# A change to a kernel

A Trainium2 kernel in raw Bass for eight cores. Each change is traced through the code before it is run; then its result is given, and at the end why.

## The inputs

From the reference program:

~~~python
kernel_name = 'mk_sandwich_d1_jaxref_1024_6cb6ac'
def setup_inputs(seed: int = 0):
    np.random.seed(seed)
    _w = jnp.asarray
    def _L0_attn_setup():
        import jax, jax.numpy as jnp
        import numpy as np
        EMB, HEADS, HIDDEN = (1024, 16, 64)
        BS, N = (2, 2048)
        key = jax.random.key(seed)
        ks = jax.random.split(key, 7)
        s_in = 1.0 / np.sqrt(EMB)
        s_u = 1.0 / np.sqrt(HEADS * HIDDEN)
        return {'x': jax.random.normal(ks[0], (BS, N, EMB), dtype=jnp.float32), 'w_q': jax.random.uniform(ks[1], (EMB, HEADS * HIDDEN), jnp.float32, -s_in, s_in), 'w_k': jax.random.uniform(ks[2], (EMB, HEADS * HIDDEN), jnp.float32, -s_in, s_in), 'w_v': jax.random.uniform(ks[3], (EMB, HEADS * HIDDEN), jnp.float32, -s_in, s_in), 'w_u': jax.random.uniform(ks[4], (HEADS * HIDDEN, EMB), jnp.float32, -s_u, s_u), 'b_u': jax.random.uniform(ks[5], (EMB,), jnp.float32, -s_u, s_u)}
    _L0_attn_in = _L0_attn_setup()
    def _L0_ffn_setup():
        import jax, jax.numpy as jnp
        import numpy as np
        from jax import lax
        T, B, I, M, O = (256, 64, 1024, 1024, 1024)
        def _xavier(key, shape):
            fan_out, fan_in = shape
            limit = float(np.sqrt(6.0 / (fan_in + fan_out)))
            return jax.random.uniform(key, shape, jnp.float32, -limit, limit)
        key = jax.random.key(seed)
        ks = jax.random.split(key, 9)
        x = jax.random.normal(ks[0], (T, B, I), jnp.float32)
        return {'x': x, 'wf': _xavier(ks[1], (M, I)), 'uf': _xavier(ks[2], (M, M)), 'bf': jnp.zeros((M,), jnp.float32), 'wi': _xavier(ks[3], (M, I)), 'ui': _xavier(ks[4], (M, M)), 'bi': jnp.zeros((M,), jnp.float32), 'wc': _xavier(ks[5], (M, I)), 'uc': _xavier(ks[6], (M, M)), 'bc': jnp.zeros((M,), jnp.float32), 'wo': _xavier(ks[7], (O, I)), 'uo': _xavier(ks[8], (O, M)), 'bo': jnp.zeros((O,), jnp.float32), 'in_c': jnp.zeros((M,), jnp.float32)}
    _L0_ffn_in = _L0_ffn_setup()
    _d = {
        "L0_attn_x": _L0_attn_in["x"],
        "L0_attn_w_q": _L0_attn_in["w_q"],
        "L0_attn_w_k": _L0_attn_in["w_k"],
        "L0_attn_w_v": _L0_attn_in["w_v"],
        "L0_attn_w_u": _L0_attn_in["w_u"],
        "L0_attn_b_u": _L0_attn_in["b_u"],
        "L0_ffn_wf": _L0_ffn_in["wf"],
        "L0_ffn_uf": _L0_ffn_in["uf"],
        "L0_ffn_bf": _L0_ffn_in["bf"],
        "L0_ffn_wi": _L0_ffn_in["wi"],
        "L0_ffn_ui": _L0_ffn_in["ui"],
        "L0_ffn_bi": _L0_ffn_in["bi"],
        "L0_ffn_wc": _L0_ffn_in["wc"],
        "L0_ffn_uc": _L0_ffn_in["uc"],
        "L0_ffn_bc": _L0_ffn_in["bc"],
        "L0_ffn_wo": _L0_ffn_in["wo"],
        "L0_ffn_uo": _L0_ffn_in["uo"],
        "L0_ffn_bo": _L0_ffn_in["bo"],
        "L0_ffn_in_c": _L0_ffn_in["in_c"],
    }
    _x0 = _d["L0_attn_x"]
    _d["L0_attn_x"] = jax.random.normal(jax.random.fold_in(jax.random.key(seed), 1), (16, 2048, 1024), dtype=_x0.dtype)
    del _x0
    return _d
~~~

## The kernel

This version passes the check below. Parts that the changes do not touch are left out, as marked.

~~~python
import numpy as np
import ml_dtypes
import concourse.bass as bass
import concourse.mybir as mybir
from concourse.bass_utils import run_bass_kernel_spmd
F32 = mybir.dt.float32
BF16 = mybir.dt.bfloat16
I32 = mybir.dt.int32
AF = mybir.ActivationFunctionType
ALU = mybir.AluOpType
NCORES = 8
SEQ = 2048
D = 1024
NB = 16
NT = 16
# ... lines 16 to 19 left out
KVS = 64 * NB
LAG = 2
NZ = 16 * NB
NEX = 3
U0 = KVS - 16
UGAP = 10
UPRE = 3
END = U0 + UGAP * UPRE + 6
NU = 2 * NT
NF = 8 * NT
NL2 = 4
FORDER = [15, 14, 13, 12] + list(range(12))
FGROUPS = [(4 * g, 4) for g in range(7)] + [(28, 2), (30, 2)]
FFN = ("wu", "wf", "wi", "wc", "uf", "ui", "uc", "uo", "wo")
def sub3(a, off, d1, d2):
    return bass.AP(a.tensor, a.offset + off, [[a.ap[0][0], a.ap[0][1]], d1, d2])
def build_program():
# ... lines 37 to 39 left out
    def din(name, shape, dt=F32):
        return nc.dram_tensor(name, shape, dt, kind="ExternalInput").ap()
# ... lines 42 to 47 stand in the diff
    wv_d = din("wv", [4, 128, 2048])
    bu_d = din("bu", [1, D])
    ffn_d = {n: din(n, [128, 8192]) for n in FFN}
    bgate_d = din("bgate", [128, 24])
    inc_d = din("in_c", [128, 8])
# ... lines 53 to 58 stand in the diff
    x1d = dint("x1d", [NT, NQ, D], F32)
    ln2 = dint("ln2", [NT, 128, 2048], BF16)
    top = [16512]
    def at(name, cols, dt, off=None, parts=128):
        size = cols * (2 if dt == BF16 else 4)
        if off is None:
            off = top[0]
            top[0] += (size + 31) // 32 * 32
        return nc.alloc_sbuf_tensor_at(name, [parts, cols], dt, offset=off, align_bytes=32).ap()
# ... lines 68 to 70 left out
    lnf = [at("lnf0", 16384, BF16)]
# ... lines 72 to 74 left out
    wb = [at(f"wb{i}", 6144, BF16) for i in range(2)]
    o_kf = here()
    kf = [at(f"kf{i}", 4096, BF16) for i in range(2)]
# ... lines 78 to 80 left out
    ex = [at(f"ex{i}", 1024, BF16) for i in range(NEX)]
    o_qb = here()
    qb = [at(f"qb{i}", 1024, BF16) for i in range(2)]
# ... lines 84 to 86 left out
    o_cuo = here()
    top[0] += 4096
    o_xs = here()
    xs = [at(f"xs{i}", 1024, F32) for i in range(4)]
    o_lnb = here()
    lnb = [at(f"lnb{i}", 1024, BF16) for i in range(4)]
    identb = at("identb", 128, BF16)
    ones1 = at("ones1", 128, BF16)
# ... lines 95 to 102 stand in the diff
    nw = [[at(f"nw{p}_{i}", 4, F32) for i in range(3)] for p in range(2)]
    ubn = [at(f"ubn{i}", 12, F32) for i in range(2)]
# ... lines 105 to 122 left out
    oft = [at(f"oft{i}", 2048, BF16, o_kf + 4096 * i) for i in range(2)]
    l2 = [at("l2_0", 2048, BF16, o_va), at("l2_1", 2048, BF16, o_va + 4096),
          at("l2_2", 2048, BF16, o_kf + 8192), at("l2_3", 2048, BF16, o_kf + 12288)]
    l2x = [at(f"l2x_{i}", 2048, BF16, o_va + 8320 + 4096 * i) for i in range(2)]
    cc = at("cc", 2048, F32, o_w + 16384)
# ... lines 128 to 133 stand in the diff
    bu_row = at("bu_row", 1024, BF16, o_lnb + 4096)
    bo_row = at("bo_row", 1024, BF16, o_lnb + 6144)
# ... lines 136 to 139 left out
    with ctx:
        E = ctx.enter_context
        def sem(name):
            return E(nc.semaphore(name))
# ... lines 144 to 164 stand in the diff
        s_k = sem("s_k")
        s_kev = sem("s_kev")
        s_v = sem("s_v")
        s_vev = sem("s_vev")
        s_s = sem("s_s")
        s_exp = sem("s_exp")
        s_msk = sem("s_msk")
        s_av = sem("s_av")
# ... lines 173 to 179 stand in the diff
        s_um = sem("s_um")
        s_lm = sem("s_lm")
        s_xsh = sem("s_xsh")
        s_x1 = sem("s_x1")
# ... lines 184 to 190 stand in the diff
        s_gg = sem("s_gg")
# ... lines 192 to 206 left out
        blk = E(nc.Block())
# ... lines 208 to 225 stand in the diff
                sp.dma_start(out=wb[u % 2], in_=wscr[u % 4]).then_inc(s_w[u % 2], 16)
            def store_nrm(a):
                b, n = divmod(a, 4)
                for blk in range(2):
                    sp.wait_ge(s_nrm, 2 * a + blk + 1)
                    sp.dma_start(out=ofd[b, 128 * blk:128 * (blk + 1), 256 * n:256 * (n + 1)],
                                 in_=nrm[a % 2][blk]).then_inc(s_nst[a % 2], 16)
            def load_ffn(name):
                sp.wait_ge(s_cf[name], 64)
                for h in range(2):
# ... lines 236 to 250 stand in the diff
                t, st = divmod(w, 2)
                sp.dma_start(out=xmt[w % 2], in_=xm[t, 128 * st:128 * (st + 1), :]
                             ).then_inc(s_xm[w % 2], 16)
            def u_stores(w):
                t, st = divmod(w, 2)
# ... lines 256 to 278 stand in the diff
                    sp.wait_ge(s_wo, 2 * (k - 7))
                sp.dma_start(out=l2f[k % 8], in_=ln2[FORDER[k]]).then_inc(s_fl[k % 8], 16)
            def load_x1(f):
                t, st = FORDER[f // 2], f % 2
                if f >= 8:
# ... lines 284 to 297 stand in the diff
                u = G // 16 + 1
                if i == 1 and 4 <= u < 64:
                    load_w(u)
                if i == 6 and u - 1 < 4:
# ... lines 302 to 316 stand in the diff
                    load_ffn("wu")
                    load_ffn("wf")
                if G == 64 * 15 + 3:
# ... lines 320 to 329 stand in the diff
                    sp.wait_ge(s_v, KVS)
                    load_ffn("uf")
                    load_ffn("ui")
# ... lines 333 to 339 stand in the diff
            for t in range(NT):
# ... lines 341 to 373 left out
        def _(gp):
            gp.memset(eps, EPS)
            gp.memset(identb, 0.0).then_inc(s_setup, 1)
            def cast_w(u):
                for k, src in enumerate((wk_d, wv_d, wq_d)):
                    gp.dma_start(out=wb[u % 2][:, 2048 * k:2048 * (k + 1)], in_=src[u]
                                 ).then_inc(s_wc[u % 2], 16)
            cast_w(0)
            gp.wait_ge(s_setup, 1)
            gp.affine_select(out=identb, in_=identb, compare_op=ALU.not_equal,
                             fill=1.0, base=0, pattern=[[-1, 128]], channel_multiplier=1
                             ).then_inc(s_setup, 1)
            gp.memset(ones1, 1.0).then_inc(s_setup, 1)
            for i in range(2):
                gp.memset(qb[i], 0.0)
            for i in range(NEX):
                ms = gp.memset(ex[i], 0.0)
            ms.then_inc(s_setup, 1)
# ... lines 392 to 418 stand in the diff
                    gp.wait_ge(s_v, 16 * (u - 1))
                    gp.wait_ge(s_wst[u % 2], 16)
                    cast_w(u)
                if i == 12 and 6 <= G // 16 < 6 + 4 * len(FFN):
                    name, h = FFN[(G // 16 - 6) // 4], (G // 16 - 6) % 4
                    gp.dma_start(out=ffnb[name][:, 2048 * h:2048 * (h + 1)],
# ... lines 425 to 437 stand in the diff
                    w = UPRE + 2 * t + (m >= 5)
                    if m in (2, 6) and w < NU:
                        apply_l2(w)
            for g, (f0, size) in enumerate(FGROUPS):
                gp.wait_ge(s_frs, g + 1)
                for k in range(size):
                    f = f0 + k
                    gp.wait_ge(s_x1r[f % 8], 16 * (f // 8 + 1))
                    gp.tensor_scalar(x1r[f % 8], x1r[f % 8], 1.0, unm[g % 2][:, k:k + 1],
                                     ALU.mult, ALU.add).then_inc(s_xn, 1)
        @blk.vector
        def _(ve):
            ndve = [0]
            def chain(inst):
                ndve[0] += 1
                inst.then_inc(s_dve, 1)
# ... lines 454 to 468 stand in the diff
                chain(ve.bn_stats(bn[:, 6:12], src[:, 512:1024]))
# ... lines 470 to 539 left out
            def normalize(a, blk):
                ve.wait_ge(s_av, 16 * a + (8 if blk == 0 else 16))
                if a >= 2:
                    ve.wait_ge(s_nst[a % 2], 32 * (a // 2))
                r = rec[a % 2][blk]
                chain(ve.reciprocal(sub3(r, 0, [1, 4], [1, 1]),
                                    sub3(PB, 512 * blk + 64, [65, 4], [1, 1])))
                chained()
                ve.tensor_tensor(sub3(nrm[a % 2][blk], 0, [64, 4], [1, 64]),
                                 sub3(PB, 512 * blk, [65, 4], [1, 64]),
                                 sub3(r, 0, [1, 4], [0, 64]), ALU.mult).then_inc(s_nrm, 1)
            def ln_all(z):
# ... lines 552 to 573 stand in the diff
                        ln_second(z)
                    if r == 2:
                        ln_mean(z)
                if G < KVS and G % 2 == 1:
                    k = G // 2
                    g4, hl = divmod(k % 8, 2)
# ... lines 580 to 607 stand in the diff
                    zero = sub3(mtab, 0, [64, 4], [1, 64])
# ... lines 609 to 612 left out
            ve.tensor_scalar(sub3(cb[0], 1792, [64, 4], [1, 64]), sub3(mtab, 0, [64, 4], [1, 64]),
                             0.0, incc[:, 7:8], ALU.mult, ALU.add).then_inc(s_c0, 1)
# ... lines 615 to 658 left out
        def _(sc):
            nact = [0]
# ... lines 661 to 670 stand in the diff
                sc.wait_ge(s_act, nact[0])
            def u_rs(w):
                p = w % 2
                sc.wait_ge(s_um, w + 1)
                small_chain(sc.activation(urs[p][:, 0:1], umv[0][:, 1:2], AF.Ln, bias=eps[:, 0:1]))
                small_chain(sc.activation(urs[p][:, 0:1], urs[p][:, 0:1], AF.Exp, scale=-0.5))
                sc.activation(unm[p][:, 0:1], negm[0], AF.Identity,
                              scale=urs[p][:, 0:1]).then_inc(s_urs, 1)
# ... lines 679 to 687 left out
            def shift_x(w):
                p = w % 2
                sc.wait_ge(s_xm[p], 16 * (w // 2 + 1))
                sc.wait_ge(s_urs, w + 1)
                sc.activation(xmt[p], xmt[p], AF.Identity,
                              bias=unm[p][:, 0:1]).then_inc(s_xsh, 1)
            def evac_q(u):
# ... lines 695 to 731 stand in the diff
                    n = 8 * t + m
# ... lines 733 to 738 stand in the diff
                    sc.activation(f, P[:, 0:256], AF.Sigmoid, bias=bgate[:, m:m + 1])
                    sc.activation(i, P[:, 256:512], AF.Sigmoid,
                                  bias=bgate[:, 8 + m:9 + m]).then_inc(s_gfa, 1)
                    sc.wait_ge(s_gg, n + 1)
# ... lines 743 to 746 left out
            for st in range(2):
                sc.wait_ge(s_cuo, st + 1)
                sc.copy(cuo[st], PT[2 + st]).then_inc(s_cuoe, 1)
            for f in range(NU):
                sc.wait_ge(s_wo, f + 1)
                if f >= 8:
                    sc.wait_ge(s_y, f - 7)
# ... lines 754 to 774 stand in the diff
                te.wait_ge(s_msk, A + 1)
                te.wait_ge(s_vev, A + 1)
                for blk in range(i // 8, 2):
                    if i == 0 and a > 0:
                        te.wait_ge(s_nrm, 2 * a - 1 + blk)
                    for hq in range(4):
                        q0 = 256 * hq + 128 * blk
                        mm = te.matmul(PB[:, 512 * blk + 65 * hq:512 * blk + 65 * (hq + 1)],
# ... lines 783 to 785 left out
                                       skip_group_check=True)
                mm.then_inc(s_av, 1)
            def k_half(G):
                u, i = divmod(G, 16)
                k, half = divmod(i, 2)
# ... lines 791 to 838 stand in the diff
                        te.wait_ge(s_vev, KVS)
# ... lines 840 to 845 stand in the diff
                                  oft[t % 2][:, 256 * dc + 128 * st:256 * dc + 128 * (st + 1)],
                                  W["wu"][:, 1024 * dc + 512 * j:1024 * dc + 512 * (j + 1)],
                                  start=(dc == 0), stop=False, skip_group_check=True)
                if dc1 == 8:
                    for j in range(2):
                        mm = te.matmul(PT[3][:, 512 * j:512 * (j + 1)], ones1[0:1, :],
                                       bu_row[0:1, 512 * j:512 * (j + 1)],
                                       start=False, stop=True, skip_group_check=True)
                    mm.then_inc(s_u, 1)
            def gate_x(n):
# ... lines 856 to 867 stand in the diff
                    te.wait_ge(s_gact, n - 2)
# ... lines 869 to 874 left out
            def gate_u(n):
                t, m = divmod(n, 8)
                P = PT[n % 3]
# ... lines 878 to 883 left out
                for gi, name in ((0, "uf"), (1, "ui"), (2, "uc")):
                    for jc in range(8):
                        mm = te.matmul(P[:, 256 * gi:256 * (gi + 1)],
                                       W[name][:, 1024 * jc + 128 * m:1024 * jc + 128 * (m + 1)],
                                       cb[t % 2][:, 256 * jc:256 * (jc + 1)],
                                       start=False, stop=(jc == 7), skip_group_check=True)
# ... lines 890 to 901 stand in the diff
                    v_tile(G)
                    if i == 13:
                        q_quad(G // 16)
                    if i == 14:
# ... lines 906 to 919 stand in the diff
            def wo_tile(f):
                k, st = divmod(f, 2)
# ... lines 922 to 971 left out
def keys_for_core(core):
    return (128 * np.arange(16)[:, None] + tile_order(core)[None, :]).reshape(-1)
# ... lines 974 to 983 left out
def by_quad(w):
    w = np.asarray(w)
    return np.ascontiguousarray(
        w.reshape(8, 128, 4, 256).transpose(2, 1, 0, 3).reshape(4, 128, 2048))
# ... lines 988 to 996 stand in the diff
        "wv": by_quad(w["L0_attn_w_v"]),
# ... lines 998 to 1019 left out
~~~

## The check

Each version is built for the chip and then run in the instruction-level simulator with its race detector on. The run must end, and the outputs must be finite and agree with the reference within bounds. A version can fail by a data race, a semaphore race, a deadlock, NaN or inf, wrong values, a read of memory that it has not written, or a refusal by the build. The simulator fills memory that was never written with NaN and refuses most reads of bytes that still belong to an earlier tile.

## Change 1, to the kernel above

~~~diff
--- before.py
+++ after.py
@@ -42,6 +42,7 @@
     def dint(name, shape, dt):
         return nc.dram_tensor(name, shape, dt, kind="Internal").ap()
     xg = din("xg", [NB, SEQ, D])
+    xt_d = din("xt", [NB, 16, 128, D])
     xm = din("xm", [NT, NQ, D])
     wq_d = din("wq", [4, 128, 2048])
     wk_d = din("wk", [4, 128, 2048])
@@ -53,6 +54,7 @@
     bo_d = din("bo", [1, D])
     masks_d = din("masks", [128, 256], BF16)
     y = nc.dram_tensor("y", [NT, NQ, D], F32, kind="ExternalOutput").ap()
+    mrd = dint("mrd", [NZ, 256], F32)
     wscr = dint("wscr", [4, 128, 6144], BF16)
     ffnb = {n: dint(n + "_b", [128, 8192], BF16) for n in FFN}
     ofd = dint("ofd", [NB, NQ, D], BF16)
@@ -95,8 +97,8 @@
     mtab = at("mtab", 256, BF16)
     bnb = [at(f"bnb{i}", 12, F32) for i in range(4)]
     mv = [at(f"mv{i}", 2, F32) for i in range(4)]
-    nm = [at(f"nm{i}", 1, F32) for i in range(4)]
-    rs = [at(f"rs{i}", 1, F32) for i in range(4)]
+    mr = [at(f"mr{i}", 2, F32) for i in range(4)]
+    bc = [at(f"bc{i}", 256, F32) for i in range(4)]
     eps = at("eps", 1, F32)
     bgate = at("bgate_sb", 24, F32)
     incc = at("incc_sb", 8, F32)
@@ -128,6 +130,8 @@
     gates = [[at(f"gt{i}_{k}", 256, F32, o_ex + 3072 * i + 1024 * k) for k in range(3)]
              for i in range(2)]
     tt = [at(f"tt{i}", 256, F32, o_qb + 1024 * i) for i in range(4)]
+    xt = [xs[3]] + [at(f"xt{i}", 1024, F32, o_lnb + 4096 * (i - 1)) for i in (1, 2)]
+    ofr = [at(f"ofr{i}", 1024, BF16, o_cuo + 2048 * i) for i in range(2)]
     xmt = xs[0:2]
     x1t = xs[2:4]
     l2b = lnb[0:2]
@@ -144,21 +148,37 @@
         PA = E(nc.psum_tensor("PA", [128, 2048], F32)).ap()
         PB = E(nc.psum_tensor("PB", [128, 2048], F32)).ap()
         PT = [PA[:, 0:1024], PA[:, 1024:2048], PB[:, 0:1024], PB[:, 1024:2048]]
-        KP = PB[:, 1024:1536]
-        VP = PB[:, 1536:1792]
+        SP2 = [PA[:, 0:512], PA[:, 512:1024]]
+        T0 = [PB[:, 512 * i:512 * (i + 1)].bitcast(BF16) for i in range(2)]
+        TO = PB[:, 1536:2048].bitcast(BF16)
+        TL = [PA[:, 1024:1536].bitcast(BF16), PB[:, 1024:1536].bitcast(BF16)]
+        KP = [PA[:, 1024:1536], PA[:, 1536:2048]]
+        VP = [PB[:, 1024:1280], PB[:, 1536:1792]]
+        def n_scores(A, pl):
+            a, i = divmod(A, 16)
+            return 24 * a + (2 * i + pl + 1 if i < 8 else 9 + i)
+        def k_bank(u, k):
+            return KP[(9 * u + (8 if k == 7 else k)) % 2]
+        def q_bank(u):
+            return KP[(9 * u + 7) % 2]
         s_setup = sem("s_setup")
         s_small = sem("s_small")
         s_brow = sem("s_brow")
         s_wst = [sem(f"s_wst{i}") for i in range(2)]
         s_wc = [sem(f"s_wc{i}") for i in range(2)]
         s_cf = {n: sem("s_cf_" + n) for n in FFN}
-        s_x = [sem(f"s_ldx{i}") for i in range(4)]
-        s_tr = [sem(f"s_tr{i}") for i in range(4)]
+        s_x = [sem(f"s_ldx{i}") for i in range(3)]
+        s_xt = [sem(f"s_ldxt{i}") for i in range(3)]
+        s_ms = [sem(f"s_ms{i}") for i in range(4)]
+        s_bc = [sem(f"s_bc{i}") for i in range(4)]
+        s_t0 = sem("s_t0")
+        s_e0 = sem("s_e0")
         s_dve = sem("s_dve")
         s_act = sem("s_act")
         s_st = sem("s_st")
         s_rs = sem("s_rs")
         s_ap = sem("s_ap")
+        s_sh = sem("s_sh")
         s_q = sem("s_q")
         s_qe = sem("s_qe")
         s_w = [sem(f"s_w{i}") for i in range(2)]
@@ -173,7 +193,9 @@
         s_nrm = sem("s_nrm")
         s_nst = [sem(f"s_nst{i}") for i in range(2)]
         s_wl = {n: sem("s_wl_" + n) for n in FFN}
-        s_of = [sem(f"s_of{i}") for i in range(2)]
+        s_ofr = [sem(f"s_ofr{i}") for i in range(2)]
+        s_tof = sem("s_tof")
+        s_oe = sem("s_oe")
         s_xm = [sem(f"s_xm{i}") for i in range(2)]
         s_u = sem("s_u")
         s_urs = sem("s_urs")
@@ -184,7 +206,8 @@
         s_lrs = sem("s_lrs")
         s_l2a = sem("s_l2a")
         s_x1st = [sem(f"s_x1st{i}") for i in range(2)]
-        s_tr2 = [sem(f"s_tr2_{i}") for i in range(2)]
+        s_t2 = sem("s_t2")
+        s_l2e = sem("s_l2e")
         s_l2st = [sem(f"s_l2st{i}") for i in range(2)]
         s_c0 = sem("s_c0")
         s_gfi = sem("s_gfi")
@@ -208,18 +231,29 @@
         @blk.sync
         def _(sp):
             def load_x(z):
-                if z >= 4:
+                if z >= 3:
+                    sp.wait_ge(s_ap if z < 19 else s_st, z - 2)
+                b, j = divmod(z, 16)
+                sp.dma_start(out=xs[z % 3], in_=xg[b, 128 * j:128 * (j + 1), :]
+                             ).then_inc(s_x[z % 3], 16)
+            def load_xt(z):
+                if z >= 19:
+                    sp.wait_ge(s_ap, z - 2)
+                elif z > 16:
+                    sp.wait_ge(s_t0, 16)
+                b, j = divmod(z, 16)
+                sp.dma_start(out=xt[(z - 16) % 3], in_=xt_d[b, j]).then_inc(s_xt[(z - 16) % 3], 16)
+            def store_stats(z):
+                sp.wait_ge(s_rs, z + 1)
+                sp.dma_start(out=bass.AP(mrd.tensor, mrd.offset + 256 * z, [[2, 128], [1, 2]]),
+                             in_=mr[z % 4]).then_inc(s_ms[z % 4], 16)
+            def load_stats(z):
+                sp.wait_ge(s_ms[z % 4], 16 * ((z - 16) // 4 + 1))
+                if z >= 20:
                     sp.wait_ge(s_ap, z - 3)
-                b, j = divmod(z, 16)
-                sp.dma_start(out=xs[z % 4], in_=xg[b, 128 * j:128 * (j + 1), :]
-                             ).then_inc(s_x[z % 4], 16)
-            def transpose_ln(z):
-                b, j = divmod(z, 16)
-                sp.wait_ge(s_ap, z + 1)
-                if b >= 2:
-                    sp.wait_ge(s_v, 64 * (b - 1))
-                sp.dma_start_transpose(out=sub3(lnf[b % 2], 128 * j, [2048, 8], [1, 128]),
-                                       in_=lnb[z % 4]).then_inc(s_tr[z % 4], 16)
+                sp.dma_start(out=bc[z % 4],
+                             in_=bass.AP(mrd.tensor, mrd.offset + 256 * z, [[0, 128], [1, 256]])
+                             ).then_inc(s_bc[z % 4], 16)
             def load_w(u):
                 sp.wait_ge(s_v, 16 * (u - 1))
                 sp.wait_ge(s_wst[u % 2], 32)
@@ -236,15 +270,14 @@
                     sp.dma_start(out=W[name][:, 4096 * h:4096 * (h + 1)],
                                  in_=ffnb[name][:, 4096 * h:4096 * (h + 1)]
                                  ).then_inc(s_wl[name], 16)
-            def load_of(t):
+            def load_ofr(w):
+                t, st = divmod(w, 2)
                 for i in range(2):
                     sp.wait_ge(s_nst[i], 64 * (t + 1))
-                if t >= 2:
-                    sp.wait_ge(s_u, 2 * (t - 1))
-                for blk in range(2):
-                    sp.dma_start_transpose(out=sub3(oft[t % 2], 128 * blk, [256, 8], [1, 128]),
-                                           in_=ofd[t, 128 * blk:128 * (blk + 1), :]
-                                           ).then_inc(s_of[t % 2], 16)
+                if w >= 2:
+                    sp.wait_ge(s_tof, w - 1)
+                sp.dma_start(out=ofr[w % 2], in_=ofd[t, 128 * st:128 * (st + 1), :]
+                             ).then_inc(s_ofr[w % 2], 16)
             def load_xm(w):
                 if w >= 2:
                     sp.wait_ge(s_x1, w - 1)
@@ -256,23 +289,11 @@
                 sp.wait_ge(s_x1, w + 1)
                 sp.dma_start(out=x1d[t, 128 * st:128 * (st + 1), :], in_=x1t[w % 2]
                              ).then_inc(s_x1st[w % 2], 16)
-                sp.wait_ge(s_l2a, w + 1)
-                if t >= NL2:
-                    sp.wait_ge(s_l2st[t % 2], 16 * (t // 2 - 1))
-                    sp.wait_ge(s_gg, 8 * (t - NL2 + 1))
-                elif t < 2:
-                    sp.wait_ge(s_av, U0)
-                else:
-                    sp.wait_ge(s_s, KVS)
-                sp.dma_start_transpose(out=sub3(l2[t % NL2], 128 * st, [256, 8], [1, 128]),
-                                       in_=l2b[w % 2]).then_inc(s_tr2[w % 2], 16)
                 if w + 2 < NU:
                     load_xm(w + 2)
-                if st == 1 and t + 2 < NT:
-                    load_of(t + 2)
+                    load_ofr(w + 2)
             def store_l2(t):
-                sp.wait_ge(s_tr2[0], 16 * (t + 1))
-                sp.wait_ge(s_tr2[1], 16 * (t + 1))
+                sp.wait_ge(s_l2e, 2 * (t + 1))
                 sp.dma_start(out=ln2[t], in_=l2[t % NL2]).then_inc(s_l2st[t % 2], 16)
             def load_final(k):
                 if k >= 8:
@@ -284,14 +305,13 @@
                     sp.wait_ge(s_yst[f % 8], 16 * (f // 8))
                 sp.dma_start(out=x1r[f % 8], in_=x1d[t, 128 * st:128 * (st + 1), :]
                              ).then_inc(s_x1r[f % 8], 16)
-            for z in range(4):
+            for z in range(3):
                 load_x(z)
             sp.dma_start(out=mtab, in_=masks_d).then_inc(s_small, 16)
             sp.dma_start(out=bgate, in_=bgate_d).then_inc(s_small, 16)
             sp.dma_start(out=incc, in_=inc_d).then_inc(s_small, 16)
-            for z in range(4):
-                transpose_ln(z)
-                load_x(z + 4)
+            for z in range(3, 6):
+                load_x(z)
             for G in range(END + 16):
                 A, i = G - 16, G % 16
                 a = A // 16
@@ -302,15 +322,28 @@
                     sp.wait_ge(s_wc[(u - 1) % 2], 48 * ((u - 1) // 2 + 1))
                     sp.dma_start(out=wscr[u - 1], in_=wb[(u - 1) % 2]
                                  ).then_inc(s_wst[(u - 1) % 2], 16)
-                if G < 16:
-                    transpose_ln(4 + G)
-                    load_x(8 + G)
+                if G < 17:
+                    load_x(6 + G)
+                if G == 10:
+                    load_xt(16)
+                if 11 <= G < 15:
+                    store_stats(5 + G)
+                if 12 <= G < 16:
+                    load_stats(4 + G)
+                if G == 14:
+                    load_xt(17)
+                    load_xt(18)
+                if G == 18:
+                    load_xt(19)
                 z = 15 + G // 4
-                if G >= 20 and G % 4 == 1:
-                    if z < NZ:
-                        transpose_ln(z)
-                    if z + 4 < NZ:
-                        load_x(z + 4)
+                if G >= 20 and z < NZ:
+                    if G % 4 == 0:
+                        store_stats(z)
+                    if G % 4 == 1:
+                        if z + 3 < NZ:
+                            load_x(z + 3)
+                        load_xt(z)
+                        load_stats(z)
                 if i == 4 and 1 <= a <= 64:
                     store_nrm(a - 1)
                 if G == 16 * 48 + 3:
@@ -320,10 +353,10 @@
                     sp.wait_ge(s_v, 64 * 15)
                     load_ffn("wi")
                     load_ffn("wc")
+                if A == U0 - 8:
+                    load_ofr(0)
+                    load_ofr(1)
                 if A == U0 + 1:
-                    sp.wait_ge(s_s, U0)
-                    load_of(0)
-                    load_of(1)
                     sp.wait_ge(s_ap, NZ)
                     load_xm(0)
                     load_xm(1)
@@ -333,7 +366,7 @@
                     load_ffn("uc")
                 if A >= U0:
                     w, r = divmod(A - U0, UGAP)
-                    if r == 4 and 1 <= w <= UPRE:
+                    if r == 5 and 1 <= w <= UPRE:
                         u_stores(w - 1)
                     if r == 8 and w >= 2 and w % 2 == 0:
                         store_l2(w // 2 - 1)
@@ -392,27 +425,43 @@
             for i in range(2):
                 ms = gp.memset(sub3(va[i], 64, [65, 64], [1, 1]), 1.0)
             ms.then_inc(s_setup, 1)
-            def apply_ln(z):
+            def apply_rows(z):
                 gp.wait_ge(s_rs, z + 1)
                 if z >= 4:
-                    gp.wait_ge(s_tr[z % 4], 16 * (z // 4))
-                gp.tensor_scalar(lnb[z % 4], xs[z % 4], nm[z % 4], rs[z % 4],
+                    gp.wait_ge(s_t0, z - 3)
+                gp.tensor_scalar(lnb[z % 4], xs[z % 3], mr[z % 4][:, 0:1], mr[z % 4][:, 1:2],
                                  ALU.add, ALU.mult).then_inc(s_ap, 1)
+            def apply_ln(z):
+                b, j = divmod(z, 16)
+                k = (z - 16) % 3
+                gp.wait_ge(s_xt[k], 16 * ((z - 16) // 3 + 1))
+                gp.wait_ge(s_bc[z % 4], 16 * ((z - 16) // 4 + 1))
+                if b >= 2:
+                    gp.wait_ge(s_v, 64 * (b - 1))
+                x3 = sub3(xt[k], 0, [128, 8], [1, 128])
+                gp.tensor_tensor(x3, x3, sub3(bc[z % 4], 0, [0, 8], [2, 128]), ALU.add
+                                 ).then_inc(s_sh, 1)
+                gp.wait_ge(s_sh, z - 15)
+                gp.tensor_tensor(sub3(lnf[b % 2], 128 * j, [2048, 8], [1, 128]), x3,
+                                 sub3(bc[z % 4], 1, [0, 8], [2, 128]), ALU.mult).then_inc(s_ap, 1)
             def apply_l2(w):
                 gp.wait_ge(s_lrs, w + 1)
                 if w >= 2:
-                    gp.wait_ge(s_tr2[w % 2], 16 * (w // 2))
+                    gp.wait_ge(s_t2, w - 1)
                 gp.tensor_scalar(l2b[w % 2], x1t[w % 2], lrs[w % 2][:, 0:1],
                                  lnmr[w % 2][:, 0:1], ALU.mult, ALU.add).then_inc(s_l2a, 1)
             for z in range(4):
-                apply_ln(z)
-            cast_w(1)
+                apply_rows(z)
             for G in range(END + 16):
                 A, i = G - 16, G % 16
-                if G < 16:
-                    apply_ln(4 + G)
-                z = 16 + G // 4
-                if G >= 16 and G % 4 == 3 and z < NZ:
+                if G < 12:
+                    apply_rows(4 + G)
+                if G == 5:
+                    cast_w(1)
+                if G in (13, 15, 17):
+                    apply_ln(16 + (G - 13) // 2)
+                z = 15 + G // 4
+                if G >= 19 and G % 4 == 3 and z < NZ:
                     apply_ln(z)
                 if G in (17, 33):
                     u = G // 16 + 1
@@ -425,13 +474,12 @@
                                  in_=ffn_d[name][:, 2048 * h:2048 * (h + 1)]
                                  ).then_inc(s_cf[name], 16)
                 if A == U0 + 1:
-                    for k in range(4):
-                        gp.wait_ge(s_tr[k], 16 * (NZ // 4))
+                    gp.wait_ge(s_ap, NZ)
                     gp.dma_start(out=bu_row[0:1, :], in_=bu_d).then_inc(s_brow, 16)
                     gp.dma_start(out=bo_row[0:1, :], in_=bo_d).then_inc(s_brow, 16)
                 if A >= U0:
                     w, r = divmod(A - U0, UGAP)
-                    if 1 <= w <= UPRE and r == 3:
+                    if 1 <= w <= UPRE and r == 4:
                         apply_l2(w - 1)
             for t in range(NT):
                 for m in range(8):
@@ -454,15 +502,19 @@
             def chained():
                 ve.wait_ge(s_dve, ndve[0])
             def ln_first(z):
-                ve.wait_ge(s_x[z % 4], 16 * (z // 4 + 1))
-                chain(ve.bn_stats(bnb[z % 4][:, 0:6], xs[z % 4][:, 0:512]))
+                ve.wait_ge(s_x[z % 3], 16 * (z // 3 + 1))
+                chain(ve.bn_stats(bnb[z % 4][:, 0:6], xs[z % 3][:, 0:512]))
             def ln_second(z):
-                chain(ve.bn_stats(bnb[z % 4][:, 6:12], xs[z % 4][:, 512:1024]))
+                chain(ve.bn_stats(bnb[z % 4][:, 6:12], xs[z % 3][:, 512:1024]))
             def ln_mean(z):
+                if 4 <= z < 20:
+                    ve.wait_ge(s_ap, z - 3)
+                elif z >= 20:
+                    ve.wait_ge(s_ms[z % 4], 16 * ((z - 16) // 4))
                 chained()
                 chain(ve.bn_aggr(mv[z % 4], bnb[z % 4]))
                 chained()
-                ve.tensor_scalar(nm[z % 4], mv[z % 4][:, 0:1], -1.0, None,
+                ve.tensor_scalar(mr[z % 4][:, 0:1], mv[z % 4][:, 0:1], -1.0, None,
                                  ALU.mult).then_inc(s_st, 1)
             def full_stats(src, bn, dst):
                 chain(ve.bn_stats(bn[:, 0:6], src[:, 0:512]))
@@ -552,22 +604,26 @@
                 ln_first(z)
                 ln_second(z)
                 ln_mean(z)
-            for z in range(4):
+            for z in range(6):
                 ln_all(z)
             for G in range(END + 16):
                 A, i = G - 16, G % 16
                 a = A // 16
                 if G == 16:
                     ve.wait_ge(s_small, 48)
+                if 0 <= a < 64 and i == LAG + 8:
+                    normalize(a, 0)
+                if 1 <= a <= 64 and i == LAG:
+                    normalize(a - 1, 1)
                 if 1 <= G <= KVS:
                     g = G - 1
                     ve.wait_ge(s_v, G)
                     ve.tensor_copy(sub3(va[(g // 16) % 2], 260 * (g % 16), [65, 4], [1, 64]),
-                                   sub3(VP, 0, [64, 4], [1, 64])).then_inc(s_vev, 1)
+                                   sub3(VP[g % 2], 0, [64, 4], [1, 64])).then_inc(s_vev, 1)
                 z, r = 16 + G // 4, G % 4
-                if G < 16:
-                    ln_all(4 + G)
-                elif z < NZ:
+                if G < 14:
+                    ln_all(6 + G)
+                elif 20 <= z < NZ:
                     if r == 0:
                         ln_first(z)
                     if r == 1:
@@ -580,28 +636,24 @@
                     ve.wait_ge(s_k, k + 1)
                     ve.tensor_copy(kf[(G // 16) % 2][:, 2048 * hl + 512 * g4:
                                                      2048 * hl + 512 * (g4 + 1)],
-                                   KP).then_inc(s_kev, 1)
+                                   k_bank(G // 16, k % 8)).then_inc(s_kev, 1)
                 if 0 <= A < KVS:
                     zc = 48 if i >= 3 else 0
                     diag = sub3(ex[A % NEX], 16 * i - zc, [256, 4], [1, 16 + zc])
-                    ve.wait_ge(s_exp, A + 1)
+                    ve.wait_ge(s_exp, n_scores(A, 1))
                     ve.tensor_tensor(diag, diag, sub3(mtab, 48 - zc, [64, 4], [1, 16 + zc]),
                                      ALU.min).then_inc(s_msk, 1)
-                if 0 <= a < 64 and i == LAG + 8:
-                    normalize(a, 0)
-                if 1 <= a <= 64 and i == LAG:
-                    normalize(a - 1, 1)
                 if A >= U0:
                     w, r = divmod(A - U0, UGAP)
-                    if w < UPRE and r == 4:
+                    if w < UPRE and r == 5:
                         u_first(w)
-                    if w < UPRE and r == 5:
+                    if w < UPRE and r == 6:
                         u_mean(w)
-                    if w < UPRE and r == 8:
+                    if w < UPRE and r == 9:
                         u_add(w)
-                    if 1 <= w <= UPRE and r == 0:
+                    if 1 <= w <= UPRE and r == 1:
                         l2_first(w - 1)
-                    if 1 <= w <= UPRE and r == 1:
+                    if 1 <= w <= UPRE and r == 2:
                         l2_mean(w - 1)
                 if U0 + 2 <= A < U0 + 10:
                     mc = A - U0 - 2
@@ -661,10 +713,36 @@
             def rstd(z):
                 nact[0] += 1
                 sc.wait_ge(s_st, z + 1)
-                sc.activation(rs[z % 4], mv[z % 4][:, 1:2], AF.Ln,
+                r = mr[z % 4][:, 1:2]
+                sc.activation(r, mv[z % 4][:, 1:2], AF.Ln,
                               bias=eps[:, 0:1]).then_inc(s_act, 1)
                 sc.wait_ge(s_act, nact[0])
-                sc.activation(rs[z % 4], rs[z % 4], AF.Exp, scale=-0.5).then_inc(s_rs, 1)
+                sc.activation(r, r, AF.Exp, scale=-0.5).then_inc(s_rs, 1)
+            def evac_t0(z):
+                sc.wait_ge(s_t0, z + 1)
+                sc.copy(sub3(lnf[0], 128 * z, [2048, 8], [1, 128]),
+                        sub3(T0[z % 2], 0, [128, 8], [1, 128])).then_inc(s_e0, 1)
+            def evac_of(w):
+                t, st = divmod(w, 2)
+                sc.wait_ge(s_tof, w + 1)
+                if t >= 2:
+                    sc.wait_ge(s_u, 2 * (t - 1))
+                else:
+                    sc.wait_ge(s_s, n_scores(U0 - 1, 1))
+                sc.copy(sub3(oft[t % 2], 128 * st, [256, 8], [1, 128]),
+                        sub3(TO, 0, [128, 8], [1, 128])).then_inc(s_oe, 1)
+            def evac_l2(w):
+                t, st = divmod(w, 2)
+                sc.wait_ge(s_t2, w + 1)
+                if t >= NL2:
+                    sc.wait_ge(s_l2st[t % 2], 16 * (t // 2 - 1))
+                    sc.wait_ge(s_gg, 8 * (t - NL2 + 1))
+                elif t < 2:
+                    sc.wait_ge(s_av, U0)
+                else:
+                    sc.wait_ge(s_s, n_scores(KVS - 1, 1))
+                sc.copy(sub3(l2[t % NL2], 128 * st, [256, 8], [1, 128]),
+                        sub3(TL[w >= UPRE], 0, [128, 8], [1, 128])).then_inc(s_l2e, 1)
             def small_chain(inst):
                 nact[0] += 1
                 inst.then_inc(s_act, 1)
@@ -695,37 +773,54 @@
                 sc.wait_ge(s_q, u + 1)
                 if u == 0:
                     sc.wait_ge(s_setup, SETUP)
-                sc.copy(qb[u % 2][0:64, 0:512], KP[0:64, :])
-                sc.copy(qb[u % 2][64:128, 512:1024], KP[64:128, :]).then_inc(s_qe, 1)
+                sc.copy(qb[u % 2][0:64, 0:512], q_bank(u)[0:64, :])
+                sc.copy(qb[u % 2][64:128, 512:1024], q_bank(u)[64:128, :]).then_inc(s_qe, 1)
             sc.wait_ge(s_setup, 1)
             for z in range(4):
                 rstd(z)
+            for z in range(4):
+                if z >= 2:
+                    rstd(z + 2)
+                evac_t0(z)
             for G in range(END + 16):
                 A, i = G - 16, G % 16
                 a = A // 16
                 if 0 <= A < KVS:
                     vs = 16 * i
-                    sc.wait_ge(s_s, A + 1)
                     if A >= NEX:
                         sc.wait_ge(s_av, A - NEX + 1)
-                    sc.activation(sub3(ex[A % NEX], vs, [256, 4], [1, 256 - vs]),
-                                  sub3(PT[A % 2], vs, [256, 4], [1, 256 - vs]),
-                                  AF.Exp, scale=1.0 / 64.0).then_inc(s_exp, 1)
-                if G < 16:
-                    rstd(4 + G)
+                    if i < 8:
+                        for pl in range(2):
+                            sc.wait_ge(s_s, n_scores(A, pl))
+                            sc.activation(sub3(ex[A % NEX], 512 * pl + vs, [256, 2], [1, 256 - vs]),
+                                          sub3(SP2[pl], vs, [256, 2], [1, 256 - vs]),
+                                          AF.Exp, scale=1.0 / 64.0).then_inc(s_exp, 1)
+                    else:
+                        sc.wait_ge(s_s, n_scores(A, 1))
+                        sc.activation(sub3(ex[A % NEX], vs, [256, 4], [1, 256 - vs]),
+                                      sub3(SP2[A % 2], vs - 128, [128, 4], [1, 256 - vs]),
+                                      AF.Exp, scale=1.0 / 64.0).then_inc(s_exp, 1)
+                if G < 14:
+                    rstd(6 + G)
+                if G < 12:
+                    evac_t0(4 + G)
                 z = 16 + G // 4
-                if G >= 16 and G % 4 == 3 and z < NZ:
+                if G >= 16 and G % 4 == 3 and 20 <= z < NZ:
                     rstd(z)
                 if G < KVS and i == 14:
                     evac_q(G // 16)
                 if A >= U0:
                     w, r = divmod(A - U0, UGAP)
-                    if w < UPRE and r == 6:
+                    if w < UPRE and r == 0:
+                        evac_of(w)
+                    if w < UPRE and r == 7:
                         u_rs(w)
-                    if w < UPRE and r == 7:
+                    if w < UPRE and r == 8:
                         shift_x(w)
-                    if 1 <= w <= UPRE and r == 2:
+                    if 1 <= w <= UPRE and r == 3:
                         l2_rs(w - 1)
+                    if 1 <= w <= UPRE and r == 5:
+                        evac_l2(w - 1)
             sc.wait_ge(s_small, 48)
             for t in range(NT):
                 for m in range(8):
@@ -733,6 +828,14 @@
                     w = UPRE + 2 * t + (m >= 5)
                     f, i, g = gates[n % 2]
                     P = PT[n % 3]
+                    if m == 0 and t > 0 and w - 1 < NU:
+                        evac_l2(w - 1)
+                    if m == 4 and w < NU:
+                        evac_l2(w)
+                    if m == 0 and w < NU:
+                        evac_of(w)
+                    if m == 4 and w + 1 < NU:
+                        evac_of(w + 1)
                     sc.wait_ge(s_gfi, n + 1)
                     if n >= 2:
                         sc.wait_ge(s_c, n - 1)
@@ -754,21 +857,27 @@
                 sc.activation(hs[f % 8], PT[f % 4], AF.Tanh).then_inc(s_h, 1)
         @blk.tensor
         def _(te):
-            def scores(A):
+            def scores(A, pl):
                 a, i = divmod(A, 16)
                 vs = 16 * i
                 if i == 0:
                     te.wait_ge(s_qe, a + 1)
                 if i % 4 == 0:
-                    te.wait_ge(s_kev, 8 * a + i // 2 + 2)
-                if A >= 2:
-                    te.wait_ge(s_exp, A - 1)
-                for pl in range(2):
-                    mm = te.matmul(sub3(PT[A % 2], 512 * pl + vs, [256, 2], [1, 256 - vs]),
-                                   kf[a % 2][:, 2048 * pl + 128 * i:2048 * pl + 128 * (i + 1)],
-                                   sub3(qb[a % 2], 256 * pl + vs, [512, 2], [1, 256 - vs]),
-                                   start=True, stop=True, skip_group_check=True)
-                mm.then_inc(s_s, 1)
+                    te.wait_ge(s_kev, 8 * a + i // 2 + pl + 1)
+                if i < 8:
+                    if A >= 1:
+                        te.wait_ge(s_exp, n_scores(A - 1 if i else A - 2 + pl, pl))
+                    out = sub3(SP2[pl], vs, [256, 2], [1, 256 - vs])
+                else:
+                    if pl == 0:
+                        te.wait_ge(s_exp, n_scores(7, i % 2) + 24 * a if i < 10
+                                   else n_scores(A - 2, 1))
+                    out = sub3(SP2[A % 2], vs - 128 + 256 * pl, [128, 2], [1, 256 - vs])
+                mm = te.matmul(out, kf[a % 2][:, 2048 * pl + 128 * i:2048 * pl + 128 * (i + 1)],
+                               sub3(qb[a % 2], 256 * pl + vs, [512, 2], [1, 256 - vs]),
+                               start=(i < 8 or pl == 0), stop=True, skip_group_check=True)
+                if i < 8 or pl == 1:
+                    mm.then_inc(s_s, 1)
             def av(A):
                 a, i = divmod(A, 16)
                 vs = 16 * i
@@ -791,48 +900,79 @@
                 g4, hl = divmod(k, 2)
                 b, n = divmod(u, 4)
                 if half == 0:
-                    if G > 0:
-                        te.wait_ge(s_kev, 8 * u + k)
-                    if i == 14:
-                        te.wait_ge(s_qe, u + 1)
+                    if k == 0 and u > 0:
+                        te.wait_ge(s_qe, u)
+                    elif k == 7:
+                        te.wait_ge(s_kev, 8 * u + 7)
+                    elif 8 * u + k >= 2:
+                        te.wait_ge(s_kev, 8 * u + k - 1)
                     if i == 0:
                         if u < 4:
                             te.wait_ge(s_wc[u % 2], 48 * (u // 2 + 1))
                         else:
                             te.wait_ge(s_w[u % 2], 16 * (u // 2 - 1))
                     if n == 0 and hl == 0:
-                        for j in range(4 * g4, 4 * g4 + 4):
-                            te.wait_ge(s_tr[j % 4], 16 * (4 * b + g4 + 1))
+                        te.wait_ge(s_ap if b else s_e0, 16 * b + 4 * g4 + 4)
                 for dmc in range(4 * half, 4 * half + 4):
-                    mm = te.matmul(KP, wb[u % 2][:, 256 * dmc + 128 * hl:256 * dmc + 128 * (hl + 1)],
+                    mm = te.matmul(k_bank(u, k), wb[u % 2][:, 256 * dmc + 128 * hl:256 * dmc + 128 * (hl + 1)],
                                    lnf[b % 2][:, 2048 * dmc + 512 * g4:2048 * dmc + 512 * (g4 + 1)],
                                    start=(dmc == 0), stop=(dmc == 7), skip_group_check=True)
                 if half == 1:
                     mm.then_inc(s_k, 1)
             def q_quad(u):
                 b = u // 4
-                te.wait_ge(s_kev, 8 * u + 7)
+                te.wait_ge(s_kev, 8 * u + 6)
                 for pl in range(2):
                     for dmc in range(8):
                         col = 4096 + 256 * dmc + 128 * pl
-                        mm = te.matmul(KP[:, 256 * pl:256 * (pl + 1)], wb[u % 2][:, col:col + 128],
+                        mm = te.matmul(q_bank(u)[:, 256 * pl:256 * (pl + 1)], wb[u % 2][:, col:col + 128],
                                        sub3(lnf[b % 2], 2048 * dmc, [128, 16], [1, 16]),
                                        start=(dmc == 0), stop=(dmc == 7), skip_group_check=True)
                 mm.then_inc(s_q, 1)
             def v_tile(G):
                 u, i = divmod(G, 16)
                 b = u // 4
-                if G > 0:
-                    te.wait_ge(s_vev, G)
+                if G > 1:
+                    te.wait_ge(s_vev, G - 1)
                 for dmc in range(8):
-                    mm = te.matmul(VP, lnf[b % 2][:, 2048 * dmc + 128 * i:2048 * dmc + 128 * (i + 1)],
+                    mm = te.matmul(VP[G % 2], lnf[b % 2][:, 2048 * dmc + 128 * i:2048 * dmc + 128 * (i + 1)],
                                    wb[u % 2][:, 2048 + 256 * dmc:2048 + 256 * (dmc + 1)],
                                    start=(dmc == 0), stop=(dmc == 7), skip_group_check=True)
                 mm.then_inc(s_v, 1)
+            def transpose_x(z):
+                te.wait_ge(s_ap, z + 1)
+                if z == 0:
+                    te.wait_ge(s_setup, 2)
+                if z >= 2:
+                    te.wait_ge(s_e0, z - 1)
+                for c in range(8):
+                    mm = te.transpose(T0[z % 2][:, 128 * c:128 * (c + 1)],
+                                      lnb[z % 4][:, 128 * c:128 * (c + 1)], identb)
+                mm.then_inc(s_t0, 1)
+            def transpose_of(w):
+                te.wait_ge(s_ofr[w % 2], 16 * (w // 2 + 1))
+                if w == 0:
+                    te.wait_ge(s_vev, KVS)
+                else:
+                    te.wait_ge(s_x1, w)
+                for c in range(8):
+                    mm = te.transpose(TO[:, 128 * c:128 * (c + 1)],
+                                      ofr[w % 2][:, 128 * c:128 * (c + 1)], identb)
+                mm.then_inc(s_tof, 1)
+            def transpose_l2(w):
+                te.wait_ge(s_l2a, w + 1)
+                if w < UPRE:
+                    te.wait_ge(s_kev, KVS // 2)
+                    if w > 0:
+                        te.wait_ge(s_l2e, w)
+                for c in range(8):
+                    mm = te.transpose(TL[w >= UPRE][:, 128 * c:128 * (c + 1)],
+                                      l2b[w % 2][:, 128 * c:128 * (c + 1)], identb)
+                mm.then_inc(s_t2, 1)
             def u_part(w, dc0, dc1):
                 t, st = divmod(w, 2)
                 if dc0 == 0:
-                    te.wait_ge(s_of[t % 2], 32 * (t // 2 + 1))
+                    te.wait_ge(s_oe, w + 1)
                     if w == 0:
                         te.wait_ge(s_wl["wu"], 32)
                         te.wait_ge(s_brow, 32)
@@ -840,6 +980,8 @@
                         te.wait_ge(s_kev, KVS // 2)
                     else:
                         te.wait_ge(s_x1, w)
+                    if w > UPRE:
+                        te.wait_ge(s_l2e, w)
                 for dc in range(dc0, dc1):
                     for j in range(2):
                         te.matmul(PT[3][:, 512 * j:512 * (j + 1)],
@@ -856,12 +998,13 @@
                 t, m = divmod(n, 8)
                 P = PT[n % 3]
                 if m == 0:
-                    te.wait_ge(s_tr2[0], 16 * (t + 1))
-                    te.wait_ge(s_tr2[1], 16 * (t + 1))
+                    te.wait_ge(s_l2e, 2 * (t + 1))
                 if n == 0:
                     for name in ("wf", "wi", "wc"):
                         te.wait_ge(s_wl[name], 32)
-                    te.wait_ge(s_exp, KVS)
+                    te.wait_ge(s_exp, n_scores(KVS - 1, 1))
+                if n == 1:
+                    te.wait_ge(s_l2e, UPRE)
                 if n == 2:
                     te.wait_ge(s_nrm, 128)
                 if n >= 3:
@@ -890,12 +1033,18 @@
                     if gi == 1:
                         mm.then_inc(s_gfi, 1)
                 mm.then_inc(s_gg, 1)
+            for z in range(4):
+                transpose_x(z)
             for G in range(END + 16):
                 A, i = G - 16, G % 16
                 if 0 <= A < KVS:
-                    scores(A)
+                    scores(A, 0)
                 if G < KVS and i != 14:
                     k_half(G)
+                if G < 12:
+                    transpose_x(4 + G)
+                if 0 <= A < KVS:
+                    scores(A, 1)
                 if LAG <= A < KVS + LAG:
                     av(A - LAG)
                 if G < KVS:
@@ -906,14 +1055,26 @@
                         k_half(G)
                 if A >= U0:
                     w, r = divmod(A - U0, UGAP)
-                    if r < 4 and w < UPRE:
-                        u_part(w, 2 * r, 2 * r + 2)
+                    if r == 0 and w < UPRE:
+                        transpose_of(w)
+                    if 1 <= r < 5 and w < UPRE:
+                        u_part(w, 2 * r - 2, 2 * r)
+                    if r == 5 and 1 <= w <= UPRE:
+                        transpose_l2(w - 1)
             gate_x(0)
             for n in range(NF):
                 t, m = divmod(n, 8)
                 w = UPRE + 2 * t + (m >= 5)
                 if n + 1 < NF:
                     gate_x(n + 1)
+                if m == 0 and t > 0 and w - 1 < NU:
+                    transpose_l2(w - 1)
+                if m == 4 and w < NU:
+                    transpose_l2(w)
+                if m == 0 and w < NU:
+                    transpose_of(w)
+                if m == 4 and w + 1 < NU:
+                    transpose_of(w + 1)
                 if m in (1, 5) and w < NU:
                     u_part(w, 0, 8)
                 gate_u(n)
@@ -988,9 +1149,12 @@
 _CACHE = {}
 def fused_in_map(x, w, c):
     rows = rows_for_core(c)
+    xg = np.ascontiguousarray(x[:, keys_for_core(c), :])
     cols = [np.asarray(w["L0_ffn_" + n]).reshape(8, 128).T for n in ("bf", "bi", "bc")]
     m = {
-        "xg": np.ascontiguousarray(x[:, keys_for_core(c), :]),
+        "xg": xg,
+        "xt": np.ascontiguousarray(xg.reshape(NB, 16, 128, 8, 128).transpose(0, 1, 4, 3, 2)
+                                   ).reshape(NB, 16, 128, D),
         "xm": np.ascontiguousarray(x[:, rows, :]),
         "wq": by_quad(w["L0_attn_w_q"]),
         "wk": by_quad(w["L0_attn_w_k"]),
~~~

### Trace

1. Hunks in diff order.
 - Host and DRAM: new input `xt`, scratch `mrd`.
 - SBUF: `nm`/`rs` become `mr[4]`; `bc[4]` is added (4 KiB). `xt` = `xs[3]` plus two tiles over `lnb`; `ofr` lies over `o_cuo`.
 - PSUM: scores `SP2` = PA banks 0,1; `KP` = PA 2,3; `VP` = PB 2,3; `T0` = PB 0,1; `TO` = PB 3; `TL` = PA 2, then PB 2.
 - Semaphores: `s_tr`, `s_of`, `s_tr2` go; `s_xt`, `s_ms`, `s_bc`, `s_t0`, `s_e0`, `s_sh`, `s_ofr`, `s_tof`, `s_oe`, `s_t2`, `s_l2e` come.
 - sync: loads over 3 `xs` slots, stats through `mrd`, no DMA transposes.
 - gpsimd: `apply_rows` for z<16, `apply_ln` on transposed x after that.
 - vector: six early LNs; `normalize` moves up; UGAP phases shift by one.
 - scalar: exp split by plane for i<8; PSUM evacuations.
 - tensor: per-plane scores, alternating K and V banks, PE transposes.

2. `xs` slots. `load_x(z)` waits `s_ap if z < 19 else s_st, z - 2`. For z=3, `s_ap`≥1 means rows 0 are applied. For z=18, `s_ap`≥16 means row 15 is applied. For z=19, `s_st`≥17 means the mean of tile 16 is done; later tiles are read from `xs` only by statistics. Coverage: 0..5 up front, 6..22 for G<17, then G=21 gives z+3=23. No tile is skipped.

3. `mr` and `mv` slots. Is `mr[0]` overwritten by z=20 while the store of 16 reads it? `ln_mean(20)` waits `s_ms[0]` ≥ 16*((20-16)//4) = 16, so that store is complete, and `store_stats(16)` itself waited `s_rs`≥17. For z=24 the value is 32. For z=4..19 the wait `s_ap`≥z-3 covers `apply_rows(z-4)`. ACT writes column 1 only after `s_st`≥z+1. This closes.

4. `mrd` and `bc`. `load_stats(z)` waits for the full 16 of its store before issue, as the Trainium skill's DMA page demands for a DMA that reads what another wrote. Reuse of `bc[z%4]` waits `s_ap`≥z-3, which is `apply_ln(z-4)`. The row holds 128 pairs (-mean, rstd); strides `[2, 128]` at offsets 0 and 1 pick them per key.

5. `xt` slots. `load_xt(16)` goes to `xs[3]`, free now that loads use `z % 3`. Tiles 17 and 18 overlay `lnb`: `s_t0`≥16 shows all row transposes read it. `load_xt(19)` waits `s_ap`≥17, tile 16 consumed. Host layout [p, c, key] matches `x3` = `[128, 8],[1, 128]`, and the output stride 2048 per c matches what `k_half` reads. Between the two gpsimd instructions stands `gp.wait_ge(s_sh, z - 15)`; for z=16 it is 1.

6. Schedule of tiles 16 and on. Stats: vector G<14 covers 6..19, then z=20 at G=16..18; `rstd(20)` at G=19; store at G=20, loads at G=21, apply at G=23. gpsimd applies 16,17,18 at G=13,15,17 and 19 at G=19. Batch 1 needs z=19 at G=64 and z=31 at G=76; z=31 is applied at G=67. Last: z=255 at G=963, needed at G=972. `lnf` reuse waits `s_v`≥64*(b-1).

7. Startup cycle? Scalar does `rstd(6+G)`, then `evac_t0(4+G)`. `ln_mean(6+G)` needs `s_ap`≥3+G and `load_x(6+G)`, which needs `s_ap`≥4+G: rows 3+G, applied in gpsimd's preceding trip. `apply_rows(4+G)` needs `s_t0`≥1+G, transposed four trips earlier. `transpose_x(4+G)` needs `s_e0`≥3+G, tile 2+G. Everything points backwards. At G=4, `k_half` needs `s_e0`≥8: tiles 4..7 were issued at G=0..3. At G=12 it needs 16, so `T0` in PB 0,1 is evacuated before `av(0)` at G=18.

8. Score banks. `n_scores`: i=7, plane 1 gives 16; i=8 gives 17; i=15 gives 24. For i=8 the wait is `n_scores(7, 0)`+24a = 15, bank 0 drained; i=9 waits 16, bank 1. For i=0: plane 0 waits A-2 (i=14, bank 0), plane 1 waits A-1 (i=15, bank 1). For i≥8 plane 1 uses `start=False` in plane 0's bank: does it add to stale data? On the PSUM page of the Trainium skill, a first matmul clears the whole bank's bits, so plane 1's disjoint columns 256..511 overwrite. Exp maps `[128, 4]` to `[256, 4]` in the same head order.

9. K/Q banks run in sequence 9u+{k0..k6, q, k7}. k=3 waits `s_kev`≥8u+2, i.e. k=1 copied. q waits 8u+6 (k5), k7 waits 8u+7 (k6), and k0 waits `s_qe`≥u, the previous q two places back. Each is exactly the same-bank predecessor. V waits `s_vev`≥G-1 on alternating banks 2 and 3. Split scores wait `8a+i//2+pl+1`, which is `k`=2*g4+pl.

10. Moved `normalize`: `normalize(a,0)` at i=10 waits `av` of i=7, issued by tensor at i=9; `normalize(a-1,1)` at i=2 waits one issued at i=1. No wait on the vector's own later work.

11. Attention output path. `load_ofr(w)` waits both `s_nst` at 64*(t+1), eight block stores, and `s_tof`≥w-1. `transpose_of(0)` waits `s_vev`≥1024, so PB 3 is free; later ones wait `s_x1`≥w. `evac_of` for t<2 writes `kf[0]`'s bytes; the last even head is a=62, A=1007=U0-1, just the wait used. `u_part` waits `s_oe`, so `TO` is drained before PB 3 is rewritten.

12. Second LN path. `transpose_l2` w<3 uses PA 2: all K copies by `s_kev`, the last q evacuation by `s_qe`≥64 in `scores`, and `gate_x(1)` waits `s_l2e`≥3. From w=3 it is PB 2: `s_l2a` follows x1(w), and `u_part(w+1)` waits `s_l2e`≥w+1. `l2` slot reuse at t=4 waits `s_l2st[0]`≥16 and `s_gg`≥8. The slot-reuse waits removed from `u_stores` reappear in `evac_l2`.

13. FFN order. `gate_x(8)` issued at n=7 needs `s_l2e`≥4, i.e. w=3, transposed at m=4. At m=4, gpsimd has applied w at m=2. The vector lines that raise `s_lrs` in this loop are left out. Last: w=31 transposed at t=14, m=4, before gate 120 wants 32.

14. Tail aliases: `xs[0:2]` reload waits `s_ap`≥256; `bu_row` and `l2b` over `xt` follow gpsimd's own `s_ap`≥NZ.

15. Legality: the transposes are bf16 in and bf16 out with unit step, and 1024 bf16 fill one bank exactly. gpsimd touches only SBUF. `sub3` on a `.bitcast(BF16)` view depends on the view carrying its dtype in `a.tensor`; the page texts do not settle it. The SBUF total cannot be formed.

16. No fault was found. The riskiest new access is the plane-shared score bank, closed by `start=(i < 8 or pl == 0)` and `s_exp` at `n_scores(7, i % 2) + 24 * a`. The residue is the bitcast view and the unseen FFN lines. The forecast is a pass.

Verdict before the run: it passes the check (chance of passing: 80 in 100).

### Result

The version passed the check. It also gave the right result on a Trainium2 chip.

## Why change 1 passed

A near version deadlocked:

~~~text
DeadlockException: Deadlock detected!
simulate(): machine quiescent with 5 timeline(s) still parked — deadlock:
  Core 0: SP waits for ACT, ACT waits for PE, PE waits for DVE, DVE waits for SP.
  Core 0: SP is stuck at I-238 (EventSemaphore, just before kernel.py:248): s_rs (Sem135) is 20 and must be >= 21. ACT I-16037 (Activation, kernel.py:720) would add 1, but comes 8 instructions after I-16029, where ACT is stuck; 235 more instructions would add to it.
[cut]
~~~

From that version to this one:

~~~diff
--- before.py
+++ after.py
@@ -323,5 +323,5 @@
                     sp.dma_start(out=wscr[u - 1], in_=wb[(u - 1) % 2]
                                  ).then_inc(s_wst[(u - 1) % 2], 16)
-                if G < 14:
+                if G < 17:
                     load_x(6 + G)
                 if G == 10:
~~~

The place most likely to break is the handover between two load schedules for `xs`. The prologue loads tiles 0 to 5, `if G < 17:` with `load_x(6 + G)` gives 6 to 22, and the steady part starts with `load_x(z + 3)` at G=21, where z=20, so with tile 23. The ranges meet exactly.

With `G < 14` the first range ends at 19, and tiles 20, 21 and 22 are never issued. Slot 2 then receives tiles 2, 5, 8, 11, 14 and 17: `s_x[2]` stops at 96, while `ln_first(20)` waits for 16·7 = 112. The next load of that slot, tile 23, stands on sync behind `store_stats(20)` at G=20, which waits `s_rs` ≥ 21. That is the message's `s_rs` "is 20 and must be >= 21"; the ACT instruction that would add 1, at line 720, is the Exp of `rstd(20)`, since in the printed code only the Exp in `rstd` raises `s_rs`. It needs the statistics vector cannot start ("DVE waits for SP"). ACT is held 8 instructions earlier behind PE, and PE behind DVE; the printed part of the message names these engine pairs but not the semaphores of those two waits.

The rule comes from the code: every tile whose arrival count is awaited must be issued, and on its queue ahead of any wait that depends on the waiter's later work.

The trace in hindsight. Step 2 decided it: "6..22 for G<17, then G=21 gives z+3=23", which is the very boundary the near version breaks. Step 6 places the first dependents rightly: statistics of tile 20 at G=16 to 18, its store at G=20. There is a slip in step 7: at G=13 its general rule for `load_x(6 + G)` does not hold, because `load_x(19)` waits `s_st` ≥ 17, as step 2 says; that wait points backwards too. Step 16 called the plane-shared score bank the riskiest access; the near run points to the load range instead. Step 13 rested partly on left-out vector lines. The pass settles step 15's doubts about the bitcast view and the space total for this build, and the chip run gave right values.

To carry over. When a prefetch moves from a prologue loop to a steady loop with another slot count or distance, list the tile indices each part issues and check that they join without a gap, then compare the semaphore count of the first tile after the join with its wait.
